# A change to a kernel

A Trainium2 kernel in raw Bass. Each change is traced through the code before it is run; then its result is given, and at the end why.

## The inputs

From the reference program:

~~~python
kernel_name = 'mk_decoder_postln_d1_seqx_r8_991e30'
~~~

The reference program's inputs, by name, type and shape:

~~~text
x: float32 [64, 128, 128]
ctx_768: float32 [64, 77, 96]
mask_BxS2_bf1: bool [64, 77]
L0_attn_W_qkv: float32 [128, 384]
L0_attn_b_qkv: float32 [384]
L0_attn_W_proj: float32 [128, 128]
L0_attn_b_proj: float32 [128]
L0_xattn_Wq: float32 [128, 128]
L0_xattn_Wk: float32 [96, 128]
L0_xattn_Wv: float32 [96, 128]
L0_xattn_Wo: float32 [128, 128]
L0_ffn_phi_w: float32 [2048, 128]
L0_ffn_phi_b: float32 [2048]
L0_ffn_expert_w: float32 [64, 128, 128]
L0_ffn_expert_b: float32 [64, 128]
~~~

## The kernel

This version passes the check below. Parts that the changes do not touch are left out, as marked.

~~~python
from contextlib import ExitStack
import numpy as np
import concourse.bass as bass
from concourse import mybir
ALU = mybir.AluOpType
ACT = mybir.ActivationFunctionType
X = mybir.AxisListType.X
F32 = mybir.dt.float32
F32R = mybir.dt.float32r
F16 = mybir.dt.float16
BF16 = mybir.dt.bfloat16
U8 = mybir.dt.uint8
B, S, D = 64, 128, 128
TOKENS = B * S
J, JP, CD = 77, 78, 96
HEADS, HD = 16, 8
SCALE = float(HD) ** -0.5
# ... lines 18 to 30 left out
class Item:
    def __init__(self, i, c):
        self.known = isinstance(i, int)
        self.par = c % 2
# ... lines 35 to 40 left out
    def within(self, n):
        return not self.known or 0 <= self.n < n
    def after(self, per, c):
        return self.n * per + c
    def turn(self, per, c):
        return self.half * per + c
def steps(eng, n, lag, step, ahead=0, unroll=4):
    lo = (lag + 3) // 2
    hi = lo + (n - ahead - 2 * lo) // unroll * (unroll // 2)
    for k in range(2 * lo):
        step(Item(k // 2, k % 2))
    with eng.Fori(0, (hi - lo) // (unroll // 2)) as i:
        for c in range(unroll):
            step(Item(i * (unroll // 2) + lo, c))
    for k in range(2 * hi, n + lag):
        step(Item(k // 2, k % 2))
def reach(eng, sem, value):
    if not isinstance(value, int) or value > 0:
        eng.wait_ge(sem, value)
class Store:
    def __init__(self, nc, ctx, stage):
        self.nc, self.ctx, self.stage = nc, ctx, stage
    def sb(self, name, shape, dt=F32):
        return self.ctx.enter_context(self.nc.sbuf_tensor(f"{self.stage}_{name}", shape, dt))
    def ps(self, name, shape, dt=F32):
        return self.ctx.enter_context(self.nc.psum_tensor(f"{self.stage}_{name}", shape, dt))
    def sem(self, name):
        return self.ctx.enter_context(self.nc.semaphore(f"{self.stage}_{name}"))
def setup(nc, io, w):
    with ExitStack() as ctx:
        st = Store(nc, ctx, "setup")
# ... lines 72 to 78 left out
        pa = st.ps("pa", [128, 512])
        pb = st.ps("pb", [128, 512])
# ... lines 81 to 83 left out
        loads = [(wT, io["w_qkvT"].rearrange("(c e) d -> e c d", c=3)), (wproj, io["w_proj"]), (bqkv, io["b_qkv"]),
                 (bproj, io["b_proj"]), (w.consts, io["consts"])]
        cross_loads = [(w.xq, io["xq"]), (w.xk, io["xk"]), (w.xv, io["xv"]), (w.xo, io["xo"])]
        @block.sync
        def _(sync):
# ... lines 89 to 91 left out
            for p in ROWS:
                sync.dma_start(w.mask[p:p + 1, :], io["mask"]).then_inc(w.mask_loaded, 16)
        @block.scalar
        def _(act):
# ... lines 96 to 98 left out
            act.activation(warm[:], ones[:, 0:1], ACT.Exp)
        @block.vector
        def _(dve):
            dve.memset(ones[:], 1.0).then_inc(rep, 1)
            dve.memset(w.mask[:].bitcast(mybir.dt.uint32), 0).then_inc(mask_clear, 1)
            dve.memset(w.neg_half[:], -0.5)
            dve.memset(w.eps[:], EPS)
            dve.memset(w.ones16[:], 1.0)
            dve.wait_ge(loaded, 16 * len(loads))
            dve.wait_ge(rep, 1)
            for n, c in enumerate((0, 2)):
                dve.tensor_scalar(brep[:, n, :], ones[:], bqkv[:, c:c + 1], None, ALU.mult).then_inc(rep, 1)
            dve.tensor_copy(w.ident16[:], w.ident)
            dve.tensor_scalar(w.neg_ident[:], w.ident, -1.0, None, ALU.mult)
            dve.wait_ge(cross_loaded, 16 * len(cross_loads))
# ... lines 114 to 122 stand in the diff
        def _(pe):
            pe.wait_ge(loaded, 16 * len(loads))
            pe.wait_ge(rep, 3)
            pe.matmul(pa[:, 0:128], wT[:, 0, :], wT[:, 1, :], start=True, stop=True)
            pe.matmul(pa[:, 128:256], wT[:, 2, :], wproj[:], start=True, stop=True)
            pe.matmul(pb[:, 0:1], wT[:, 1, :], bqkv[:, 0:1], start=True, stop=True)
            pe.matmul(pb[:, 1:2], wT[:, 0, :], bqkv[:, 1:2], start=True, stop=True)
            pe.matmul(pb[:, 2:3], brep[:, 0, :], bqkv[:, 1:2], start=True, stop=True)
            pe.matmul(pb[:, 128:256], brep[:, 1, :], wproj[:], start=True, stop=False)
            pe.matmul(pb[:, 128:256], ones[0:1, :], bproj[:], start=False, stop=True).then_inc(folded, 1)
def attention(nc, io, w):
    GB = 4
    GROUPS = B // GB
    x_in = io["x"].rearrange("(q b s) d -> q s b d", q=4, s=S)
    with ExitStack() as ctx:
# ... lines 138 to 144 stand in the diff
        f2 = [st.sb(f"f2{i}", [128, 512]) for i in range(2)]
        mx = st.sb("mx", [128, GB])
        nb = [st.sb(f"nb{i}", [128, GB]) for i in range(2)]
        pr = [st.sb(f"pr{i}", [128, 512]) for i in range(2)]
        sums = [st.sb(f"sums{i}", [128, GB]) for i in range(2)]
        pT = [st.sb(f"pT{i}", [128, 512]) for i in range(2)]
        rinv = st.sb("rinv", [128, GB])
        y = [st.sb(f"y{i}", [128, GB, 128]) for i in range(2)]
        stats = st.sb("stats", [128, GB, 6])
# ... lines 154 to 369 stand in the diff
    with ExitStack() as ctx:
        st = Store(nc, ctx, "cross")
        cg = [st.sb(f"cg{i}", [CD, 2 * JP]) for i in range(2)]
        qkh = [st.sb(f"qkh{i}", [128, 256 + 2 * JP], F32R) for i in range(2)]
        qkl = [st.sb(f"qkl{i}", [128, 256 + 2 * JP], F32R) for i in range(2)]
        fp = [st.sb(f"fp{i}", [128, 2, JP], BF16) for i in range(2)]
        kbh = [st.sb(f"kbh{i}", [128, 2, 4, JP], F32R) for i in range(2)]
        kbl = [st.sb(f"kbl{i}", [128, 2, 4, JP], F32R) for i in range(2)]
        v32 = st.sb("v32", [J, 256])
        vr = [st.sb(f"vr{i}", [J, 256]) for i in range(2)]
        vs = [st.sb(f"vs{i}", [J, 2, HEADS, 3, 9], BF16) for i in range(2)]
        mx = [st.sb(f"mx{i}", [128, 2, 4], F32R) for i in range(2)]
# ... lines 382 to 391 left out
        stats = st.sb("stats", [128, 6])
        mv = [st.sb(f"mv{i}", [128, 2]) for i in range(2)]
        veps = st.sb("veps", [128, 1])
        rstd = [st.sb(f"rstd{i}", [128, 1]) for i in range(2)]
        xp = [st.sb(f"xp{i}", [128, 128]) for i in range(2)]
        psL = [st.ps(f"L{i}", [128, 2, 512]) for i in range(2)]
        psTh = st.ps("Th", [J, 8, 128], F16)
        psTl = st.ps("Tl", [J, 8, 128], F16)
# ... lines 400 to 403 left out
        (qk_made, qkh_ready, qkl_ready, kbh_ready, kbl_ready, v_made, v32_ready, high_ready, rest_ready, mid_ready,
         last_ready, vs_ready) = (
            st.sem(n) for n in ("qk_made", "qkh_ready", "qkl_ready", "kbh_ready", "kbl_ready", "v_made", "v32_ready",
                                "high_ready", "rest_ready", "mid_ready", "last_ready", "vs_ready"))
        s_made, mx_ready, shifted, ph_ready, p32_ready, pl_ready, t_made, pTh_ready, pTl_ready, av_made = (
            st.sem(n) for n in ("s_made", "mx_ready", "shifted", "ph_ready", "p32_ready", "pl_ready", "t_made",
                                "pTh_ready", "pTl_ready", "av_made"))
        o_sum, o_rec, on_ready, oT_made, oT_ready, pj_made, y_done, st_done, mv_ready, ve_done, rstd_ready, x2_ready, xT_made, xh_ready, xl_ready = (
# ... lines 412 to 422 left out
        def _(sync):
            sync.dma_start(w.phi[:], io["phi"].rearrange("(c r) d -> r c d", r=128)).then_inc(w.phi_loaded, 16)
            sync.dma_start(w.bias[:], io["phi_b"]).then_inc(w.phi_loaded, 16)
            def step(r):
                if r.within(PAIRS):
                    reach(sync, v_made, r.after(1, -1))
                    sync.dma_start(cg[r.par][:], io["ctxT"][:, bass.ds(r.n * 2 * JP, 2 * JP)])\
                        .then_inc(c_loaded[r.par], 16)
            steps(sync, PAIRS, 0, step)
        @block.tensor
        def _(pe):
            pe.wait_ge(consts_set, 1)
            def queries_keys(r, _):
                pe.wait_ge(c_loaded[r.par], r.turn(16, 16))
                pe.matmul(psM[:, QUERY], w.xqs[:], w.x1T[:, bass.ds(r.n * 256, 256)], start=True, stop=True)
                pe.matmul(psM[:, KEY], w.xk[:], cg[r.par][:], start=True, stop=True).then_inc(qk_made, 1)
            def own_values(r, _):
# ... lines 440 to 442 left out
                ins.then_inc(v_made, 1)
            def turn_out(r, b):
                pe.wait_ge(on_ready, r.after(2, b + 1))
                pe.transpose(psM[:, 0:128], on[:], w.ident).then_inc(oT_made, 1)
# ... lines 447 to 449 left out
            def turn_x2(r, b):
                pe.wait_ge(x2_ready, r.after(2, b + 1))
                pe.transpose(psM[:, 0:128], xp[b][:], w.ident).then_inc(xT_made, 1)
            USES = [(queries_keys, qkl_ready, 0, None), (project, y_done, 3, 1), (own_values, v32_ready, 0, None),
                    (turn_out, oT_ready, 2, 0), (project, y_done, 2, 0), (turn_x2, xl_ready, 3, 1),
                    (turn_x2, xl_ready, 2, 0), (turn_out, oT_ready, 2, 1)]
            def use_bank(k, n):
                make, _, lag, b = USES[n]
# ... lines 458 to 467 left out
            def scores(r, j):
# ... lines 469 to 484 left out
                ins.then_inc(s_made, 1)
            def shift(r, j):
# ... lines 487 to 492 left out
            def turn(r, j):
                pe.wait_ge(ph_ready, r.after(4, j + 1))
                pe.wait_ge(pl_ready, r.after(4, j + 1))
                reach(pe, pTh_ready, r.after(4, j))
                reach(pe, pTl_ready, r.after(4, j))
                for h in range(8):
                    c = slice(h % 4 * JP, h % 4 * JP + J)
                    pe.transpose(psTh[:, h, :], ph[j % 2][:, h // 4, c], w.ident16[:])
                    ins = pe.transpose(psTl[:, h, :], pl[j % 2][:, h // 4, c], w.ident16[:])
                ins.then_inc(t_made, 1)
# ... lines 503 to 516 left out
            def step(k):
                r = k - 1
                for j in range(4):
                    if r.within(PAIRS):
                        scores(r, j)
                    if j < 2:
                        use_bank(k, 2 * j)
                    r3, j3 = earlier(r, j, 3)
                    if r3.within(PAIRS):
                        values(r3, j3)
                    if j >= 2:
                        use_bank(k, 2 * j)
                    r2, j2 = earlier(r, j, 2)
                    if r2.within(PAIRS):
                        turn(r2, j2)
                    if r.within(PAIRS):
                        shift(r, j)
                    use_bank(k, 2 * j + 1)
            steps(pe, PAIRS, 3, step)
        @block.scalar
        def _(act):
            def keep_out(r, b):
                act.wait_ge(oT_made, r.after(2, b + 1))
                reach(act, pj_made, r.after(2, b))
                act.copy(oT[:], psM[:, 0:128]).then_inc(oT_ready, 1)
            def keep_high(r, b):
                act.wait_ge(xT_made, r.after(2, b + 1))
                act.copy(w.xh[:, bass.ds(r.n * 256 + b * 128, 128)], psM[:, 0:128]).then_inc(xh_ready, 1)
            def step(k):
                r = k - 1
                for j in range(4):
                    if j == 0 and k.within(PAIRS):
                        act.wait_ge(qk_made, k.after(1, 1))
                        reach(act, shifted, (k - 1).after(4, 0))
                        act.copy(qkh[k.par][:], psM[:, BOTH]).then_inc(qkh_ready, 1)
                    if j == 3 and k.within(PAIRS):
                        act.wait_ge(v32_ready, k.after(1, 1))
                        reach(act, av_made, (k - 1).after(4, 0))
                        act.copy(part(k, 0), as_heads(v32)).then_inc(high_ready, 1)
# ... lines 556 to 558 left out
                    if j == 1 and k.within(PAIRS):
                        act.wait_ge(v_made, k.after(1, 1))
                        reach(act, rest_ready, k.after(1, 0))
                        act.copy(v32[:], psM[0:J, 0:256]).then_inc(v32_ready, 1)
# ... lines 563 to 565 left out
                    if r2.within(PAIRS):
                        act.wait_ge(t_made, r2.after(4, j2 + 1))
                        reach(act, av_made, r2.after(4, j2 - 1))
                        act.copy(pTl[j % 2][:], psTl[:]).then_inc(pTl_ready, 1)
# ... lines 570 to 573 left out
                    if r.within(PAIRS):
# ... lines 575 to 577 left out
                        act.activation(ph[j % 2][:], psL[j % 2][:, :, 0:HW], ACT.Exp).then_inc(ph_ready, 1)
                        act.activation(p32[j % 2][:], psL[j % 2][:, :, 0:HW], ACT.Exp).then_inc(p32_ready, 1)
            steps(act, PAIRS, 3, step)
        @block.vector
        def _(dve):
# ... lines 583 to 593 left out
            def invert_sums(r, b):
                dve.wait_ge(o_sum, r.after(2, b + 1))
                reach(dve, on_ready, r.after(2, b))
                dve.reciprocal(orec[:], o9[:, :, 8]).then_inc(o_rec, 1)
            def divide(r, b):
                dve.wait_ge(o_rec, r.after(2, b + 1))
                reach(dve, oT_made, r.after(2, b))
                dve.tensor_tensor(on[:].rearrange("p (h e) -> p h e", h=HEADS), o9[:, :, 0:8],
                                  orec[:].unsqueeze(2).to_broadcast([128, HEADS, 8]), ALU.mult).then_inc(on_ready, 1)
# ... lines 603 to 606 left out
            def statistics(r, b):
                dve.wait_ge(y_done, r.after(2, b + 1))
                dve.bn_stats(stats[:], y[b][:]).then_inc(st_done, 1)
            def aggregate(r, b):
                dve.wait_ge(st_done, r.after(2, b + 1))
                dve.memset(w.scratch[:], 0.0)
                dve.bn_aggr(mv[b][:], stats[:]).then_inc(mv_ready, 1)
            def normalise(r, b):
                dve.wait_ge(rstd_ready, r.after(2, b + 1))
                reach(dve, xT_made, (r - 1).after(2, b + 1))
                dve.tensor_scalar(xp[b][:, 0:127], y[b][:, 0:127], mv[b][:, 0:1], rstd[b][:],
                                  ALU.subtract, ALU.mult).then_inc(x2_ready, 1)
# ... lines 619 to 621 left out
            def low_part(r, b):
                at = bass.ds(r.n * 256 + b * 128, 128)
                dve.wait_ge(xh_ready, r.after(2, b + 1))
                dve.tensor_tensor(w.xl[:, at], psM[:, 0:128], w.xh[:, at], ALU.subtract).then_inc(xl_ready, 1)
            def step(k):
                r = k - 1
                for j in range(4):
                    if r.within(PAIRS):
                        dve.wait_ge(s_made, r.after(4, j + 1))
# ... lines 631 to 717 left out
        st = Store(nc, ctx, "prep")
# ... lines 719 to 753 left out
def gather_slots(nc, io, w, psX):
    TILES = TOKENS // 128
    with ExitStack() as ctx:
        st = Store(nc, ctx, "gather")
# ... lines 758 to 760 left out
        mx = [st.sb(f"mx{i}", [128, 2, 16], F32R) for i in range(2)]
        e = [st.sb(f"e{i}", [128, 2, 16, 32]) for i in range(2)]
        rsum = [st.sb(f"rsum{i}", [128, 32]) for i in range(2)]
        rinv = [st.sb(f"rinv{i}", [128, 32]) for i in range(2)]
# ... lines 765 to 783 left out
        def _(pe):
# ... lines 785 to 804 left out
            def shift(t, j):
                pe.wait_ge(mx_ready, t.after(2, j + 1))
                for i in range(2):
                    ins = pe.matmul(psL[j][:, i, :], w.neg_ident[:],
                                    mx[j][:, i, :].unsqueeze(2).to_broadcast([128, 16, 32]), start=False, stop=True,
                                    skip_group_check=True)
                ins.then_inc(shifted, 1)
            def step(t):
                for j in range(2):
                    if t.within(TILES):
                        logits(t, j)
                    t1, j1 = earlier(t, j, 1)
                    if t1.within(TILES):
                        shift(t1, j1)
                    if (t - 2).within(TILES):
                        gather(t - 2, j)
# ... lines 821 to 828 left out
            def step(t):
                for j in range(2):
                    if j == 0 and t.known and t.n == 0:
                        copies(t)
                    tu, ju = earlier(t, j, 1)
                    if tu.within(TILES):
                        act.wait_ge(shifted, tu.after(2, ju + 1))
                        reach(act, d_ready, tu.after(2, ju - 1))
                        act.activation(e[ju][:], psL[ju][:].rearrange("p i (n s) -> p i n s", n=16), ACT.Exp)\
                            .then_inc(e_ready, 1)
                    tp = t - 1
                    if j == 1 and tp.within(TILES):
                        reach(act, x_made, tp.after(2, -2))
                        act.copy(x2h[tp.par][:], w.xres[:, bass.ds(tp.n * 128, 128)])
                        act.copy(x2[tp.par][:], w.xres[:, bass.ds(tp.n * 128, 128)]).then_inc(x2_ready, 1)
                    if j == 0 and (t + 1).within(TILES):
                        copies(t + 1)
                    if tp.within(TILES):
                        act.wait_ge(d_ready, tp.after(2, j + 1))
                        reach(act, x_made, tp.after(2, j - 1))
                        act.copy(dh[j][:], dd[tp.par][j][:, 0, :]).then_inc(dh_ready, 1)
# ... lines 850 to 852 left out
            def step(t):
                for j in range(2):
                    if t.within(TILES):
                        dve.wait_ge(l_made, t.after(2, j + 1))
                        reach(dve, shifted, t.after(2, j - 1))
                        dve.tensor_reduce(mx[j][:], psL[j][:].rearrange("p i (n s) -> p i n s", n=16), X, ALU.max)\
                            .then_inc(mx_ready, 1)
                    tu, ju = earlier(t, j, 1)
                    if tu.within(TILES):
                        dve.wait_ge(e_ready, tu.after(2, ju + 1))
                        reach(dve, rinv_ready, tu.after(2, ju - 1))
                        dve.tensor_reduce(rsum[ju][:].rearrange("p (i n) -> p i n", i=2), e[ju][:], X, ALU.add)\
                            .then_inc(sum_done, 1)
                        dve.wait_ge(sum_done, tu.after(2, ju + 1))
                        reach(dve, d_ready, tu.after(2, ju - 1))
                        dve.reciprocal(rinv[ju][:], rsum[ju][:]).then_inc(rinv_ready, 1)
                    tp = t - 1
                    if j == 1 and tp.within(TILES):
                        dve.wait_ge(x2_ready, tp.after(1, 1))
                        reach(dve, x_made, tp.after(2, -2))
                        dve.tensor_tensor(x2l[tp.par][:], x2[tp.par][:], x2h[tp.par][:], ALU.subtract)\
                            .then_inc(x2l_ready, 1)
# ... lines 875 to 877 left out
            def step(t):
                for j in range(2):
                    t3, j3 = earlier(t, j, 3)
                    if t3.within(TILES):
                        pool.wait_ge(dh_ready, t3.after(2, j3 + 1))
                        reach(pool, x_made, t3.after(2, j3 - 1))
                        pool.tensor_tensor(dl[j3][:], dd[t3.par][j3][:, 0, :], dh[j3][:], ALU.subtract)\
                            .then_inc(dl_ready, 1)
                    tu, ju = earlier(t, j, 1)
                    if tu.within(TILES):
                        pool.wait_ge(rinv_ready, tu.after(2, ju + 1))
                        reach(pool, d_read, tu.after(2, ju - 3))
                        reach(pool, dl_ready, tu.after(2, ju - 3))
                        pool.tensor_tensor(
                            dd[tu.par][ju][:].rearrange("p i (n s) -> p i n s", n=16), e[ju][:],
                            rinv[ju][:].rearrange("p (i n) -> p i n", i=2).unsqueeze(3).to_broadcast([128, 2, 16, 32]),
                            ALU.mult).then_inc(d_ready, 1)
            steps(pool, TILES, 2, step)
def run_experts(nc, w, psX):
    with ExitStack() as ctx:
        st = Store(nc, ctx, "expert")
        xt = st.sb("xt", [128, 4, 512])
        stats = st.sb("stats", [128, 16, 6])
        mv = st.sb("mv", [128, 16, 2])
        veps = st.sb("veps", [128, 16])
        rstd = st.sb("rstd", [128, 16])
# ... lines 904 to 908 left out
        psT = st.ps("T", [128, 16, 128])
# ... lines 910 to 917 left out
        def _(dve):
# ... lines 919 to 942 left out
            for c in range(4):
                dve.wait_ge(yT_made, c + 1)
                bias = w.beT[:, 16 * c:16 * c + 16].unsqueeze(1).unsqueeze(3).to_broadcast([128, 4, 16, 8])
# ... lines 946 to 1014 left out
def mix_slots(nc, w, out):
    TILES = TOKENS // 256
    with ExitStack() as ctx:
        st = Store(nc, ctx, "mix")
# ... lines 1019 to 1026 left out
        rinv = [st.sb(f"rinv{i}", [128, 256]) for i in range(2)]
# ... lines 1028 to 1030 left out
        stats = st.sb("stats", [128, 2, 6])
        mv = [st.sb(f"mv{i}", [128, 2, 2]) for i in range(2)]
        veps = st.sb("veps", [128, 2])
        rstd = [st.sb(f"rstd{i}", [128, 2]) for i in range(2)]
# ... lines 1035 to 1037 left out
        psR = st.ps("R", [128, 512])
# ... lines 1039 to 1045 left out
        yT_ready, f_made, y_done, st_done, mv_ready, ve_done, rstd_ready, res_ready = (
            st.sem(n) for n in ("yT_ready", "f_made", "y_done", "st_done", "mv_ready", "ve_done", "rstd_ready",
# ... lines 1048 to 1054 left out
            def step(k):
                t = k - 3
                if t.within(TILES):
                    sync.wait_ge(res_ready, t.after(1, 1))
                    sync.dma_start(out[bass.ds(t.n * 256, 256), :].rearrange("(b s) d -> s b d", b=2), res[t.par][:])\
                        .then_inc(stored[t.par], 16)
# ... lines 1061 to 1064 left out
        def _(pe):
# ... lines 1066 to 1075 left out
            def shift(t, j):
# ... lines 1077 to 1143 left out
        def _(act):
            def step(k):
                for j in range(4):
                    t = k - 2
                    if j == 0 and t.within(TILES):
                        act.wait_ge(y_made, t.after(4, 4))
                        reach(act, f_made, t.after(1, 0))
                        act.copy(yT[:], psY[:]).then_inc(yT_ready, 1)
                    t1, j1 = earlier(k, j, 1)
                    t3, j3 = earlier(k, j, 3)
                    if t1.within(TILES):
                        act.wait_ge(m8_ready, t1.after(4, j1 + 1))
                        reach(act, shifted, t1.after(4, j1 - 1))
                        act.copy(me[j1 % 2][:], m8[:].unsqueeze(2).to_broadcast([128, 2, 16, 8])).then_inc(me_ready, 1)
                    if t3.within(TILES):
                        act.wait_ge(r8_ready, t3.after(4, j3 + 1))
                        reach(act, r_made, t3.after(4, j3 - 1))
                        act.copy(re[j3 % 2][:], r8[:].unsqueeze(2).to_broadcast([128, 2, 16, 8])).then_inc(re_ready, 1)
# ... lines 1162 to 1166 left out
                    if t3.within(TILES):
                        act.wait_ge(r_made, t3.after(4, j3 + 1))
                        reach(act, c_ready, t3.after(4, j3 - 1))
                        act.copy(rinv[j3 % 2][:], psR[:, 0:256]).then_inc(rinv_ready, 1)
            steps(act, TILES, 2, step)
        @block.vector
        def _(dve):
            def add_residual(t):
                dve.wait_ge(f_made, t.after(1, 1))
                reach(dve, res_ready, t.after(1, -1))
                dve.tensor_tensor(y[t.par][:], psF[:], w.xres[:, bass.ds(t.n * 256, 256)]
                                  .rearrange("s (b d) -> s b d", b=2), ALU.add).then_inc(y_done, 1)
            def statistics(t):
# ... lines 1180 to 1187 left out
                ins.then_inc(mv_ready, 1)
            def normalise(t):
                dve.wait_ge(rstd_ready, t.after(1, 1))
                if not (t.known and t.n < 2):
                    dve.wait_ge(stored[t.par], t.turn(16, 0))
# ... lines 1193 to 1196 left out
            def step(k):
                for j in range(4):
# ... lines 1199 to 1223 left out
                    if t2.within(TILES):
# ... lines 1225 to 1229 left out
                        dve.reciprocal(r8[:], s8[:]).then_inc(r8_ready, 1)
            steps(dve, TILES, 3, step)
        @block.gpsimd
        def _(pool):
            def step(k):
                for j in range(4):
                    t3, j3 = earlier(k, j, 3)
                    if t3.within(TILES):
                        pool.wait_ge(rinv_ready, t3.after(4, j3 + 1))
                        reach(pool, y_made, t3.after(4, j3 - 3))
                        pool.tensor_tensor(cc[j3][:], e[j3][:],
                                           rinv[j3 % 2][:].unsqueeze(1).to_broadcast([128, 4, 256]), ALU.mult)\
                            .then_inc(c_ready, 1)
                    t = k - 2
                    if j == 2 and t.within(TILES):
                        pool.wait_ge(mv_ready, t.after(1, 1))
                        pool.tensor_tensor(veps[:], mv[t.par][:, :, 1], w.eps[:, 0:2], ALU.add).then_inc(ve_done, 1)
                        pool.wait_ge(ve_done, t.after(1, 1))
                        pool.tensor_tensor(rstd[t.par][:], veps[:], w.neg_half[:, 0:2], ALU.pow).then_inc(rstd_ready, 1)
            steps(pool, TILES, 3, step)
class Weights:
    pass
def decoder_block(nc, io, out):
    with ExitStack() as ctx:
        st = Store(nc, ctx, "kept")
        w = Weights()
        w.xres = st.sb("xres", [128, TOKENS])
# ... lines 1257 to 1259 left out
        w.ident = w.consts[:, C_IDENT:C_HEAD]
        w.head = w.consts[:, C_HEAD:C_END]
        w.ident16 = st.sb("ident16", [128, 128], F16)
        w.neg_ident = st.sb("neg_ident", [128, 128], F32R)
        w.neg_half = st.sb("neg_half", [128, 16])
        w.eps = st.sb("eps", [128, 16])
        w.scratch = st.sb("scratch", [128, 1])
        w.mask_loaded = st.sem("mask_loaded")
        w.phi_loaded, w.we_loaded, w.be_loaded = (st.sem(n) for n in ("phi_loaded", "we_loaded", "be_loaded"))
        w.phi = st.sb("phi", [128, 16, 128])
        w.bias = st.sb("bias", [128, 16])
# ... lines 1271 to 1278 stand in the diff
            w.fill = sf.sb("fill", [128, B * JP], BF16)
            w.ones16 = sf.sb("ones16", [128, 128], BF16)
            setup(nc, io, w)
            attention(nc, io, w)
            attend_context(nc, io, w)
        w.yk = w.phi
        w.w2h, w.w2l = st.sb("w2h", [128, NP], F32R), st.sb("w2l", [128, NP], F32R)
        with ExitStack() as banks:
            sl = Store(nc, banks, "slots")
            psX = sl.ps("X", [128, 4, 512])
            w.we = sl.sb("we", [128, EXPERTS, 128])
            w.beT = sl.sb("beT", [128, EXPERTS])
            with ExitStack() as second:
# ... lines 1292 to 1294 left out
                gather_slots(nc, io, w, psX)
            run_experts(nc, w, psX)
        mix_slots(nc, w, out)
def kernel(**inputs):
# ... lines 1299 to 1304 left out
    host = {
        "x": x, "xT": x.T, "ctxT": context.reshape(B * JP, CD).T, "mask": get("mask_BxS2_bf1").reshape(1, B * J),
        "w_qkvT": get("L0_attn_W_qkv").T, "b_qkv": get("L0_attn_b_qkv").reshape(3, D).T,
# ... lines 1308 to 1314 left out
    arrays, io = {}, {}
    for name, a in host.items():
        a = np.ascontiguousarray(a)
        arrays[f"in_{name}"] = a
        io[name] = nc.dram_tensor(f"in_{name}", a.shape, mybir.dt.from_np(a.dtype), kind="ExternalInput").ap()
# ... lines 1320 to 1323 left out
~~~

## The check

Each version is built for the chip and then run in the instruction-level simulator with its race detector on. The run must end, and the outputs must be finite and agree with the reference within bounds. A version can fail by a data race, a semaphore race, a deadlock, NaN or inf, wrong values, a read of memory that it has not written, or a refusal by the build. The simulator fills memory that was never written with NaN and refuses most reads of bytes that still belong to an earlier tile.

## Change 1, to the kernel above

~~~diff
--- before.py
+++ after.py
@@ -114,9 +114,9 @@
             dve.tensor_scalar(w.xqs[:], w.xq[:], SCALE, None, ALU.mult)
             dve.wait_ge(folded, 1)
             dve.tensor_copy(w.m[:], pa[:, 0:128])
-            dve.tensor_copy(w.w2[:], pa[:, 128:256])
+            dve.tensor_copy(w.w2a[:, 0:128], pa[:, 128:256])
             dve.tensor_copy(w.cvec[:], pb[:, 0:1])
-            dve.tensor_copy(w.avec[:], pb[:, 1:2])
+            dve.tensor_copy(w.w2a[:, 128:129], pb[:, 1:2])
             dve.tensor_copy(w.beta[:], pb[:, 2:3])
             dve.tensor_copy(w.b2[:], pb[:, 128:256]).then_inc(evac, 1)
         @block.tensor
@@ -138,7 +138,7 @@
         st = Store(nc, ctx, "attn")
         xTg = [st.sb(f"xTg{i}", [128, GB * 128]) for i in range(2)]
         uT = st.sb("uT", [128, 512])
-        vp = [st.sb(f"vp{i}", [128, 512]) for i in range(2)]
+        vp = [st.sb(f"vp{i}", [128, GB, 128]) for i in range(3)]
         rb = st.sb("rb", [128, GB])
         a = [st.sb(f"a{i}", [128, 512]) for i in range(2)]
         band = [st.sb(f"band{i}", [128, 512]) for i in range(6)]
@@ -154,216 +154,191 @@
         mv = [st.sb(f"mv{i}", [128, GB, 2]) for i in range(2)]
         veps = st.sb("veps", [128, GB])
         rstd = [st.sb(f"rstd{i}", [128, GB]) for i in range(2)]
-        x1 = [st.sb(f"x1{i}", [128, GB * 128]) for i in range(2)]
-        psU, psV, psR, psS, psT, psO, psX = (st.ps(n, [128, 512]) for n in ("U", "V", "R", "S", "T", "O", "X"))
+        shift = [st.sb(f"shift{i}", [128, GB]) for i in range(2)]
+        psU, psS, psT, psO, psX = (st.ps(n, [128, 512]) for n in ("U", "S", "T", "O", "X"))
+        psV = st.ps("V", [128, 2, 512])
+        V = psV[:, :, 0:258].rearrange("p i (b e) -> p i b e", b=2)
         xT_loaded = [st.sem("xT_loaded0"), st.sem("xT_loaded1")]
         x_loaded = [st.sem(f"x_loaded{q}") for q in range(4)]
         (u_made, v_made, s_made, uT_ready, v_ready, rb_ready, a_ready, f_ready, p_ready, pT_made, pT_ready,
-         o_made, mv_ready, rstd_ready, x1_ready, x1T_made, x1T_kept, x1_kept, low_ready, band_done, f2_done,
+         o_made, mv_ready, rstd_ready, shift_ready, x1_ready, x1T_made, x1T_kept, low_ready, band_done, f2_done,
          mx_done, y_chain, pool_chain) = (
             st.sem(n) for n in ("u_made", "v_made", "s_made", "uT_ready", "v_ready", "rb_ready", "a_ready",
                                 "f_ready", "p_ready", "pT_made", "pT_ready", "o_made", "mv_ready",
-                                "rstd_ready", "x1_ready", "x1T_made", "x1T_kept", "x1_kept", "low_ready",
+                                "rstd_ready", "shift_ready", "x1_ready", "x1T_made", "x1T_kept", "low_ready",
                                 "band_done", "f2_done", "mx_done", "y_chain", "pool_chain"))
         block = ctx.enter_context(nc.Block())
+        def residual(g):
+            return slice(g * 512, (g + 1) * 512)
+        def groups(k, lag):
+            return [k - lag] if 0 <= k - lag < GROUPS else []
+        STEPS = range(GROUPS + 4)
         @block.gpsimd
         def _(pool):
             for q in range(4):
                 pool.dma_start(w.xres[:, q * 2048:(q + 1) * 2048].rearrange("s (b d) -> s b d", d=D), x_in[q])\
                     .then_inc(x_loaded[q], 16)
-            def step(k):
-                g = k - 1
-                if g.within(GROUPS):
-                    pool.wait_ge(band_done, g.after(3, 1))
+            for k in STEPS:
+                for g in groups(k, 1):
+                    pool.wait_ge(band_done, 3 * g + 1)
                     pool.tensor_tensor(band[4][:], band[1][:], band[2][:], ALU.add).then_inc(low_ready, 1)
-                g = k - 3
-                if g.within(GROUPS):
-                    pool.wait_ge(x1_ready, g.after(1, 1))
-                    pool.tensor_copy(w.xres[:, bass.ds(g.n * 512, 512)], x1[g.par][:]).then_inc(x1_kept, 1)
-                g = k - 2
-                if g.within(GROUPS):
-                    pool.wait_ge(mv_ready, g.after(1, 1))
-                    pool.tensor_tensor(veps[:], mv[g.par][:, :, 1], w.eps[:, 0:GB], ALU.add).then_inc(pool_chain, 1)
-                    pool.wait_ge(pool_chain, g.after(1, 1))
-                    pool.tensor_tensor(rstd[g.par][:], veps[:], w.neg_half[:, 0:GB], ALU.pow).then_inc(rstd_ready, 1)
-            steps(pool, GROUPS, 3, step)
+                for g in groups(k, 2):
+                    pool.wait_ge(mv_ready, g + 1)
+                    pool.tensor_tensor(veps[:], mv[g % 2][:, :, 1], w.eps[:, 0:GB], ALU.add).then_inc(pool_chain, 1)
+                    pool.wait_ge(pool_chain, g + 1)
+                    reach(pool, x1_ready, g - 1)
+                    pool.tensor_tensor(rstd[g % 2][:], veps[:], w.neg_half[:, 0:GB], ALU.pow).then_inc(rstd_ready, 1)
         @block.sync
         def _(sync):
-            def step(g):
-                if not g.within(GROUPS):
-                    return
-                reach(sync, s_made, g.after(1, -1))
-                sync.dma_start(xTg[g.par][:], io["xT"][:, bass.ds(g.n * 512, 512)]).then_inc(xT_loaded[g.par], 16)
-            steps(sync, GROUPS, 0, step)
+            for g in range(GROUPS):
+                reach(sync, s_made, g - 1)
+                sync.dma_start(xTg[g % 2][:], io["xT"][:, residual(g)]).then_inc(xT_loaded[g % 2], 16)
         @block.tensor
         def _(pe):
-            def step(k):
-                g = k
-                if g.within(GROUPS):
-                    pe.wait_ge(xT_loaded[g.par], g.turn(16, 16))
-                    reach(pe, uT_ready, g.after(1, 0))
-                    pe.matmul(psU[:], w.m[:], xTg[g.par][:], start=True, stop=True).then_inc(u_made, 1)
-                    reach(pe, v_ready, g.after(1, 0))
-                    reach(pe, rb_ready, g.after(1, 0))
+            for k in STEPS:
+                for g in groups(k, 0):
+                    pe.wait_ge(xT_loaded[g % 2], 16 * (g // 2 + 1))
+                    reach(pe, uT_ready, g)
+                    pe.matmul(psU[:], w.m[:], xTg[g % 2][:], start=True, stop=True).then_inc(u_made, 1)
+                    reach(pe, v_ready, g)
+                    reach(pe, rb_ready, g)
                     for b in range(GB):
-                        xb = xTg[g.par][:, b * 128:(b + 1) * 128]
-                        pe.matmul(psV[:, b * 128:(b + 1) * 128], xb, w.w2[:], start=True, stop=True)
-                        ins = pe.matmul(psR[:, b:b + 1], xb, w.avec[:], start=True, stop=True)
+                        ins = pe.matmul(V[:, b // 2, b % 2, :], xTg[g % 2][:, b * 128:(b + 1) * 128], w.w2a[:],
+                                        start=True, stop=True, skip_group_check=True)
                     ins.then_inc(v_made, 1)
-                g = k - 2
-                if g.within(GROUPS):
-                    pe.wait_ge(p_ready, g.after(1, 1))
-                    reach(pe, pT_ready, g.after(1, 0))
+                for g in groups(k, 2):
+                    pe.wait_ge(p_ready, g + 1)
+                    reach(pe, pT_ready, g)
                     for b in range(GB):
                         c = slice(b * 128, (b + 1) * 128)
-                        ins = pe.transpose(psT[:, c], pr[g.par][:, c], w.ident)
+                        ins = pe.transpose(psT[:, c], pr[g % 2][:, c], w.ident)
                     ins.then_inc(pT_made, 1)
-                    pe.wait_ge(pT_ready, g.after(1, 1))
-                    reach(pe, mv_ready, g.after(1, 0))
+                for g in groups(k, 0):
+                    pe.wait_ge(uT_ready, g + 1)
+                    reach(pe, a_ready, g)
                     for b in range(GB):
                         c = slice(b * 128, (b + 1) * 128)
-                        ins = pe.matmul(psO[:, c], pT[g.par][:, c], vp[g.par][:, c], start=True, stop=True)
-                    ins.then_inc(o_made, 1)
-                g = k
-                if g.within(GROUPS):
-                    pe.wait_ge(uT_ready, g.after(1, 1))
-                    reach(pe, a_ready, g.after(1, 0))
+                        ins = pe.matmul(psS[:, c], uT[:, c], xTg[g % 2][:, c], start=True, stop=True)
+                    ins.then_inc(s_made, 1)
+                for g in groups(k, 2):
+                    pe.wait_ge(pT_ready, g + 1)
+                    pe.wait_ge(v_ready, g + 1)
+                    reach(pe, mv_ready, g)
                     for b in range(GB):
                         c = slice(b * 128, (b + 1) * 128)
-                        ins = pe.matmul(psS[:, c], uT[:, c], xTg[g.par][:, c], start=True, stop=True)
-                    ins.then_inc(s_made, 1)
-                g = k - 3
-                if g.within(GROUPS):
-                    pe.wait_ge(x1_ready, g.after(1, 1))
-                    reach(pe, x1T_kept, g.after(1, 0))
+                        ins = pe.matmul(psO[:, c], pT[g % 2][:, c], vp[g % 3][:, b, :], start=True, stop=True)
+                    ins.then_inc(o_made, 1)
+                for g in groups(k, 3):
+                    pe.wait_ge(x1_ready, g + 1)
+                    reach(pe, x1T_kept, g)
                     for b in range(GB):
                         c = slice(b * 128, (b + 1) * 128)
-                        ins = pe.transpose(psX[:, c], x1[g.par][:, c], w.ident)
+                        ins = pe.transpose(psX[:, c], w.xres[:, residual(g)][:, c], w.ident)
                     ins.then_inc(x1T_made, 1)
-            steps(pe, GROUPS, 3, step)
         @block.scalar
         def _(act):
-            def step(k):
-                g = k
-                if g.within(GROUPS):
-                    act.wait_ge(u_made, g.after(1, 1))
-                    reach(act, s_made, g.after(1, 0))
+            for k in STEPS:
+                for g in groups(k, 0):
+                    act.wait_ge(u_made, g + 1)
+                    reach(act, s_made, g)
                     act.activation(uT[:], psU[:], ACT.Identity, bias=w.cvec[:]).then_inc(uT_ready, 1)
-                g = k - 2
-                if g.within(GROUPS):
-                    act.wait_ge(pT_made, g.after(1, 1))
-                    reach(act, o_made, g.after(1, -1))
-                    act.copy(pT[g.par][:], psT[:]).then_inc(pT_ready, 1)
-                g = k
-                if g.within(GROUPS):
-                    act.wait_ge(rb_ready, g.after(1, 1))
-                    act.wait_ge(s_made, g.after(1, 1))
-                    reach(act, f_ready, g.after(1, -1))
+                for g in groups(k, 3):
+                    act.wait_ge(shift_ready, g + 1)
+                    for b in range(GB):
+                        ins = act.activation(w.xres[:, residual(g)][:, b * 128:(b + 1) * 128], y[g % 2][:, b, :],
+                                             ACT.Identity, bias=shift[g % 2][:, b:b + 1], scale=rstd[g % 2][:, b:b + 1])
+                    ins.then_inc(x1_ready, 1)
+                for g in groups(k, 2):
+                    act.wait_ge(pT_made, g + 1)
+                    reach(act, o_made, g - 1)
+                    act.copy(pT[g % 2][:], psT[:]).then_inc(pT_ready, 1)
+                for g in groups(k, 4):
+                    act.wait_ge(x1T_made, g + 1)
+                    act.copy(w.x1T[:, residual(g)], psX[:]).then_inc(x1T_kept, 1)
+                for g in groups(k, 0):
+                    act.wait_ge(rb_ready, g + 1)
+                    act.wait_ge(s_made, g + 1)
+                    reach(act, f_ready, g - 1)
                     for b in range(GB):
                         c = slice(b * 128, (b + 1) * 128)
-                        ins = act.activation(a[g.par][:, c], psS[:, c], ACT.Identity, bias=rb[:, b:b + 1],
-                                             scale=SCALE)
+                        ins = act.activation(a[g % 2][:, c], psS[:, c], ACT.Identity, bias=rb[:, b:b + 1], scale=SCALE)
                     ins.then_inc(a_ready, 1)
-                g = k - 1
-                if g.within(GROUPS):
-                    act.wait_ge(f_ready, g.after(1, 1))
-                    reach(act, pT_made, g.after(1, -1))
-                    reach(act, mv_ready, g.after(1, -1))
+                for g in groups(k, 1):
+                    act.wait_ge(f_ready, g + 1)
+                    reach(act, pT_made, g - 1)
+                    reach(act, mv_ready, g - 1)
                     for b in range(GB):
                         c = slice(b * 128, (b + 1) * 128)
-                        ins = act.activation(pr[g.par][:, c], f2[g.par][:, c], ACT.Exp, bias=nb[g.par][:, b:b + 1],
-                                             scale=0.5, accum_out=sums[g.par][:, b:b + 1])
+                        ins = act.activation(pr[g % 2][:, c], f2[g % 2][:, c], ACT.Exp, bias=nb[g % 2][:, b:b + 1],
+                                             scale=0.5, accum_out=sums[g % 2][:, b:b + 1])
                     ins.then_inc(p_ready, 1)
-                g = k - 3
-                if g.within(GROUPS):
-                    act.wait_ge(x1T_made, g.after(1, 1))
-                    act.copy(w.x1T[:, bass.ds(g.n * 512, 512)], psX[:]).then_inc(x1T_kept, 1)
-            steps(act, GROUPS, 3, step)
         @block.vector
         def _(dve):
             dve.wait_ge(w.mask_loaded, 16 * len(ROWS))
             dve.memset(w.fill[:].rearrange("a (b t) -> a b t", t=JP)[:, :, J], -FILL)
             dve.tensor_scalar(w.fill[:].rearrange("a (b t) -> a b t", t=JP)[:, :, 0:J],
                               w.mask[:].rearrange("a (b t) -> a b t", t=J), 1.0, FILL, ALU.subtract, ALU.mult)
-            def step(k):
-                g = k - 1
-                if g.within(GROUPS):
-                    dve.wait_ge(a_ready, g.after(1, 1))
-                    reach(dve, f_ready, g.after(1, 0))
-                    av = a[g.par][:]
+            for k in STEPS:
+                for g in groups(k, 1):
+                    dve.wait_ge(a_ready, g + 1)
+                    reach(dve, f_ready, g)
+                    av = a[g % 2][:]
                     dve.tensor_scalar(band[0][:], av, T_095, 2.0, ALU.is_gt, ALU.add)
                     dve.tensor_scalar(band[1][:], av, T_025, -1.4, ALU.is_lt, ALU.mult)
                     dve.tensor_scalar(band[2][:], av, T_01, -0.4, ALU.is_lt, ALU.mult).then_inc(band_done, 1)
-                g = k - 3
-                if g.within(GROUPS):
-                    dve.wait_ge(rstd_ready, g.after(1, 1))
-                    reach(dve, x1T_kept, g.after(1, -1))
-                    reach(dve, x1_kept, g.after(1, -1))
+                for g in groups(k, 0):
+                    dve.wait_ge(v_made, g + 1)
+                    reach(dve, a_ready, g)
+                    dve.tensor_scalar(rb[:].rearrange("p (i b) -> p i b", i=2), V[:, :, :, 128], w.beta[:], SCALE,
+                                      ALU.add, ALU.mult).then_inc(rb_ready, 1)
+                    reach(dve, o_made, g - 2)
+                    dve.tensor_tensor(vp[g % 3][:].rearrange("p (i b) e -> p i b e", i=2), V[:, :, :, 0:128],
+                                      w.b2[:].unsqueeze(1).unsqueeze(1).to_broadcast([128, 2, 2, 128]), ALU.add)\
+                       .then_inc(v_ready, 1)
+                for g in groups(k, 2):
+                    if g == 0:
+                        for q in range(4):
+                            dve.wait_ge(x_loaded[q], 16)
+                    dve.wait_ge(p_ready, g + 1)
+                    reach(dve, mv_ready, g)
+                    dve.reciprocal(rinv[:], sums[g % 2][:]).then_inc(y_chain, 1)
+                    dve.wait_ge(o_made, g + 1)
+                    dve.wait_ge(y_chain, 3 * g + 1)
+                    reach(dve, x1_ready, g - 1)
                     for b in range(GB):
-                        ins = dve.tensor_scalar(x1[g.par][:, b * 128:(b + 1) * 128], y[g.par][:, b, :],
-                                                mv[g.par][:, b, 0:1], rstd[g.par][:, b:b + 1],
-                                                ALU.subtract, ALU.mult)
-                    ins.then_inc(x1_ready, 1)
-                g = k - 1
-                if g.within(GROUPS):
-                    dve.wait_ge(band_done, g.after(3, 1))
+                        c = slice(b * 128, (b + 1) * 128)
+                        ins = dve.scalar_tensor_tensor(out=y[g % 2][:, b, :], in0=psO[:, c], scalar=rinv[:, b:b + 1],
+                                                       in1=w.xres[:, residual(g)][:, c], op0=ALU.mult, op1=ALU.add)
+                    ins.then_inc(y_chain, 1)
+                    dve.wait_ge(y_chain, 3 * g + 2)
+                    for b in range(GB):
+                        ins = dve.bn_stats(stats[:, b, :], y[g % 2][:, b, :])
+                    ins.then_inc(y_chain, 1)
+                    dve.wait_ge(y_chain, 3 * g + 3)
+                    dve.memset(w.scratch[:], 0.0)
+                    for b in range(GB):
+                        ins = dve.bn_aggr(mv[g % 2][:, b, :], stats[:, b, :])
+                    ins.then_inc(mv_ready, 1)
+                for g in groups(k, 1):
                     dve.scalar_tensor_tensor(out=band[3][:], in0=av, scalar=T_085, in1=band[0][:],
                                              op0=ALU.is_gt, op1=ALU.add).then_inc(band_done, 1)
-                g = k
-                if g.within(GROUPS):
-                    dve.wait_ge(v_made, g.after(1, 1))
-                    reach(dve, a_ready, g.after(1, 0))
-                    dve.tensor_scalar(rb[:], psR[:, 0:GB], w.beta[:], SCALE, ALU.add, ALU.mult).then_inc(rb_ready, 1)
-                g = k - 1
-                if g.within(GROUPS):
-                    dve.wait_ge(band_done, g.after(3, 2))
-                    dve.wait_ge(low_ready, g.after(1, 1))
+                    dve.wait_ge(band_done, 3 * g + 2)
+                    dve.wait_ge(low_ready, g + 1)
                     dve.tensor_tensor(band[5][:], band[4][:], band[3][:], ALU.add).then_inc(band_done, 1)
-                    dve.wait_ge(band_done, g.after(3, 3))
-                    reach(dve, p_ready, g.after(1, -1))
-                    dve.tensor_tensor(f2[g.par][:], band[5][:], av, ALU.mult).then_inc(f2_done, 1)
-                    dve.wait_ge(f2_done, g.after(1, 1))
-                    dve.tensor_reduce(mx[:], f2[g.par][:].rearrange("p (b t) -> p b t", b=GB), X, ALU.max)\
+                    dve.wait_ge(band_done, 3 * g + 3)
+                    reach(dve, p_ready, g - 1)
+                    dve.tensor_tensor(f2[g % 2][:], band[5][:], av, ALU.mult).then_inc(f2_done, 1)
+                    dve.wait_ge(f2_done, g + 1)
+                    dve.tensor_reduce(mx[:], f2[g % 2][:].rearrange("p (b t) -> p b t", b=GB), X, ALU.max)\
                        .then_inc(mx_done, 1)
-                g = k - 2
-                if g.within(GROUPS):
-                    dve.wait_ge(p_ready, g.after(1, 1))
-                    reach(dve, mv_ready, g.after(1, 0))
-                    dve.reciprocal(rinv[:], sums[g.par][:]).then_inc(y_chain, 1)
-                g = k - 1
-                if g.within(GROUPS):
-                    dve.wait_ge(mx_done, g.after(1, 1))
-                    dve.tensor_scalar(nb[g.par][:], mx[:], -0.5, None, ALU.mult).then_inc(f_ready, 1)
-                g = k
-                if g.within(GROUPS):
-                    reach(dve, o_made, g.after(1, -1))
-                    dve.tensor_tensor(vp[g.par][:].rearrange("p (b e) -> p b e", b=GB),
-                                      psV[:].rearrange("p (b e) -> p b e", b=GB),
-                                      w.b2[:].unsqueeze(1).to_broadcast([128, GB, 128]), ALU.add).then_inc(v_ready, 1)
-                g = k - 2
-                if g.within(GROUPS):
-                    if g.known and g.n == 0:
-                        for q in range(4):
-                            dve.wait_ge(x_loaded[q], 16)
-                    dve.wait_ge(o_made, g.after(1, 1))
-                    dve.wait_ge(y_chain, g.after(3, 1))
-                    reach(dve, x1_ready, g.after(1, -1))
-                    for b in range(GB):
-                        c = slice(b * 128, (b + 1) * 128)
-                        ins = dve.scalar_tensor_tensor(out=y[g.par][:, b, :], in0=psO[:, c], scalar=rinv[:, b:b + 1],
-                                                       in1=w.xres[:, bass.ds(g.n * 512 + b * 128, 128)],
-                                                       op0=ALU.mult, op1=ALU.add)
-                    ins.then_inc(y_chain, 1)
-                    dve.wait_ge(y_chain, g.after(3, 2))
-                    for b in range(GB):
-                        ins = dve.bn_stats(stats[:, b, :], y[g.par][:, b, :])
-                    ins.then_inc(y_chain, 1)
-                    dve.wait_ge(y_chain, g.after(3, 3))
-                    dve.memset(w.scratch[:], 0.0)
-                    for b in range(GB):
-                        ins = dve.bn_aggr(mv[g.par][:, b, :], stats[:, b, :])
-                    ins.then_inc(mv_ready, 1)
-            steps(dve, GROUPS, 3, step)
+                for g in groups(k, 2):
+                    dve.wait_ge(rstd_ready, g + 1)
+                    reach(dve, x1_ready, g - 1)
+                    dve.scalar_tensor_tensor(out=shift[g % 2][:], in0=mv[g % 2][:, :, 0], scalar=-1.0,
+                                             in1=rstd[g % 2][:], op0=ALU.mult, op1=ALU.mult).then_inc(shift_ready, 1)
+                for g in groups(k, 1):
+                    dve.wait_ge(mx_done, g + 1)
+                    dve.tensor_scalar(nb[g % 2][:], mx[:], -0.5, None, ALU.mult).then_inc(f_ready, 1)
 def attend_context(nc, io, w):
     PAIRS = B // 2
     HW = 4 * JP
@@ -1271,8 +1246,8 @@
         with ExitStack() as first:
             sf = Store(nc, first, "first")
             w.x1T = sf.sb("x1T", [128, TOKENS])
-            w.m, w.w2, w.b2 = sf.sb("m", [128, 128]), sf.sb("w2", [128, 128]), sf.sb("b2", [128, 128])
-            w.cvec, w.avec, w.beta = sf.sb("cvec", [128, 1]), sf.sb("avec", [128, 1]), sf.sb("beta", [128, 1])
+            w.m, w.w2a, w.b2 = sf.sb("m", [128, 128]), sf.sb("w2a", [128, 129]), sf.sb("b2", [128, 128])
+            w.cvec, w.beta = sf.sb("cvec", [128, 1]), sf.sb("beta", [128, 1])
             w.xq, w.xqs, w.xo = sf.sb("xq", [128, 128]), sf.sb("xqs", [128, 128]), sf.sb("xo", [128, 128])
             w.xk, w.xv = sf.sb("xk", [CD, 128]), sf.sb("xv", [CD, 128])
             w.mask = sf.sb("mask", [128, B * J], U8)
~~~

### Trace

1. The hunks, in order.
 - Setup evacuation: `w.w2` and `w.avec` become columns 0:128 and 128 of `w.w2a`.
 - Buffers: `vp` goes from two to three, shaped `[128, GB, 128]`.
 - PSUM and semaphores: `x1` goes, `shift` comes. `psV` becomes `[128, 2, 512]` viewed as `V`, `psR` goes, `x1_kept` becomes `shift_ready`.
 - Loops: `Fori` steps become a Python loop over `STEPS`, 20 trips.
 - Pool drops the copy into `xres`. PE merges the V and R matmuls and reorders. ACT writes x1 into `w.xres`. DVE computes `shift` and is reordered, with some waits moved or dropped.
 - Declarations: `w2a` is `[128, 129]`.

2. Is `w2a` fully written before PE reads it? `w.w2a[:, 0:128]` comes from `pa` and `w.w2a[:, 128:129]` from `pb[:, 1:2]`, both before the `evac` increment, in the setup stage. All 129 columns are covered, and no printed line still reads `w.w2` or `w.avec`. SBUF loses two `x1` buffers (4 KiB) and gains one `vp` (2 KiB), so space shrinks.

3. PSUM: U, S, T, O, X take five banks and V two, seven of eight. Block b goes to bank b//2, columns (b%2)*129 up to 258, so no matmul crosses a bank. Does the second `start=True` in a bank damage the first block? The Trainium skill's PSUM page says that the flag clears bits, not data, and each matmul here is a complete group, so the data stands.

4. Operand shapes. `V[:, :, :, 128]` is [128,2,2], matching `rb` viewed as `p i b`. `V[:, :, :, 0:128]` is [128,2,2,128], matching the `vp` view and the broadcast `b2`. Only one input is in PSUM. Three free dimensions also occur in the passing `dd` product. ACT takes `bias` and `scale` as [128,1] columns, which its engine allows. The algebra is y*rstd + (-mean*rstd), the former normalisation.

5. Deadlock, by trips.
 - k=0: U(0), V(0), ACT uT(0), S(0), DVE rb(0), `a(0)`.
 - k=1: U(1) needs `uT_ready`, `v_ready`, `rb_ready` at 1. DVE runs bands(0), rb(1), band3(0), band5(0), nb(0), giving `f_ready` 1 for pr(0).
 - k=2: T(0) needs `p_ready` 1. S(2) needs `uT_ready` 3 and `a_ready` 2. O(0) follows, needing pT(0), which ACT issues before a(2). DVE y(0) then gets `o_made` 1. Pool's low(1) needs `band_done` 4, given early in that trip, so rstd(0) is reached and shift(0) proceeds.
 - k=3: ACT x1(0) has `shift_ready` 1; PE X(0) gets `x1_ready` 1.
 - k=4: keep(0) has `x1T_made` 1, and X(1) needs `x1T_kept` 1, which arrives.
 - k=19: keep(15) runs last. No cycle appears.

6. Reuse of the new buffers.
 - vp(g) replaces vp(g-3); `reach(dve, o_made, g - 2)` means O(g-3) is finished.
 - y(g) replaces y(g-2); `x1_ready` at g-1 covers x1(g-2). `shift` and `rstd` carry the same bound.
 - mv(g) overwrites mv(g-2); DVE already waited for `rstd_ready` g-1 in shift(g-2), so pool's read is over.
 - V(g) waits for `v_ready` and `rb_ready` at g. These close.

7. Is `w.xres` overwritten too early? ACT writes group g after `shift_ready` g+1. That follows `rstd_ready`, `mv_ready` and hence DVE's residual read of group g, and DVE waited for all four `x_loaded` at g=0. PE transposes after `x1_ready`. Closed.

8. The DVE bands. Removed waits: `dve.wait_ge(band_done, g.after(3, 1))` stood before the `band[3]` operation. In the new text the second `groups(k, 1)` loop begins directly with `dve.scalar_tensor_tensor(out=band[3][:], ... in1=band[0][:]`. `band[0]` is written by DVE in the first loop, and `band[2]` carries the `band_done` increment. Does another wait stand between?

9. Middle trip k=2 or k=9: the `groups(k, 2)` block lies between. Its `dve.wait_ge(y_chain, 3 * g + 1)` is met by a reciprocal issued after the bands on the same in-order engine, and the `mv_ready`-related chain follows. That orders `band[0]` before `band[3]`. For k=16 (g=15), group 14 supplies the same wait.

10. Trip k=1: `groups(1, 2)` is empty, since 1-2 is negative. The waits after bands(0) are then `v_made` ≥ 2, `a_ready` ≥ 1, and `o_made` with value -1, which `reach` skips. `v_made` 2 comes from V(1), which waited for `v_ready` 1 and `rb_ready` 1, both from trip 0. `a_ready` 1 is already met before the bands. None depends on band(0). So `band[3]` of group 0 reads `band[0]` with no semaphore after its write.

11. Does same-engine order close that? Between the two stand `band[1]`, `band[2]`, rb(1) and vp(1). The Trainium skill's VectorE page says that the drain does not make a same-engine read-after-write safe, and that AWS's compiler wants a semaphore; it also reports that one intervening operation removed the stale data in its measurement. The values may therefore be right on silicon. But the check runs a race detector, which looks for ordering. In setup, `dve.memset(ones[:], 1.0).then_inc(rep, 1)` is followed by four memsets and still `dve.wait_ge(rep, 1)` before `ones` is read. `gather_slots` even guards a DVE overwrite against its own reciprocal with `reach(dve, rinv_ready, ...)`. Intervening instructions are not used as an ordering there.

12. The remaining DVE reads of DVE data keep waits: `band_done` 3g+2 before `band[5]`, 3g+3 before `f2`, `f2_done`, `mx_done`, and the three `y_chain` values. `shift` reads `mv` behind `rstd_ready`, which follows `mv_ready`. `band[3]` overwrite is guarded by `f_ready` g.

13. Weighing: counts, banks, values and buffer rotation all hold. The one gap is the `band[0]` read at k=1, present on every schedule because no wait in that trip depends on the band write. The forecast is a data race reported on `band[0]`, early in attention. The remaining doubt is whether the detector accepts four intervening operations as an order.

Verdict before the run: it fails with a data race (chance of passing: 22 in 100).

### Result

The version failed with a data race.

~~~text
RaceCondition: Single-core race (core 0)
READ(attn_band0) without proper synchronization with prior op WRITE(attn_band0) which is DVE instruction #21, but this READ is only synchronized with DVE instructions through #20.
Prior Instruction I-1240 : DVE TensorScalarPtr wait:S[attn_a_ready]>=1 out=[dt.float32@attn_band0_set:[[512, 128], [1, 512]]] in=[dt.float32@attn_a0_set:[[512, 128], [1, 512]], 2.944438934326172, 2] op0=AluOpType.is_gt reverse0=False op1=AluOpType.add reverse1=False apply_transpose=False is_tensor_scalar_addr=False is_scalar_tensor_tensor=False is_tensor_tensor_scan=False negate_second_output=False 
Current Instruction I-1247 : DVE TensorScalarPtr out=[dt.float32@attn_band3_set:[[512, 128], [1, 512]]] in=[dt.float32@attn_a0_set:[[512, 128], [1, 512]], 1.7346010208129883, dt.float32@attn_band0_set:[[512, 128], [1, 512]]] op0=AluOpType.is_gt reverse0=False op1=AluOpType.add reverse1=False apply_transpose=False is_tensor_scalar_addr=False is_scalar_tensor_tensor=True is_tensor_tensor_scan=False negate_second_output=False  update:S[attn_band_done]++1
~~~

## Trying a fix

Step 10 found it: I-1247 is `band[3]` of group 0 reading `attn_band0`, written by I-1240, DVE #21. The read is covered only through #20, `vp` of group 0 in queue order. The repair restores the removed `band_done` wait; no other printed read lost its guard.

~~~diff
--- before.py
+++ after.py
@@ -321,4 +321,5 @@
                     ins.then_inc(mv_ready, 1)
                 for g in groups(k, 1):
+                    dve.wait_ge(band_done, 3 * g + 1)
                     dve.scalar_tensor_tensor(out=band[3][:], in0=av, scalar=T_085, in1=band[0][:],
                                              op0=ALU.is_gt, op1=ALU.add).then_inc(band_done, 1)
~~~

The count 3g+1 is posted by `band[2]`, which follows `band[0]` on the same queue, so the read is ordered in every trip. That instruction is already issued before the wait, so no deadlock can come from it, and no count changes. The remaining risk is a second race hidden in the later trips, around `shift`, `mv` or `w.xres`, or a numerical bound; recounting those waits shows each one closed. Chance of passing: 90 in 100.

The patched version passed the check.

The run confirms that the restored `band_done` wait closes the reported pair and that the check finds no second fault behind it; the patched version was not run on a chip. The patch cures the fault and keeps the whole change. The same wait directly behind the `band[2]` operation would also order the read, but it would hold rb and vp back too.

## Why change 1 failed

The deciding rule behind the message is that a DVE read of what DVE wrote needs a wait covering the write, or an explicit drain between the two. In the passing kernel `dve.wait_ge(band_done, g.after(3, 1))` supplied it on every trip; after the change only the `y_chain` wait did, and only from k=2.

The VectorE page likewise says the automatic drain after each DVE operation does not make such a read safe, but measured that one intervening DVE operation removes the staleness. Four stand here, so on that measurement only the checker objects; this kernel was not run on a chip.

The trace in hindsight. Step 10 decided it, after step 8 found the dropped wait.

Step 13 is too wide: "no wait in that trip depends on the band write". None before the `band[3]` operation does; after it, the waits for `band_done` 2 and 3 and `low_ready` 1 all do. Step 1 says the steps "become a Python loop over `STEPS`, 20 trips"; sync instead runs `for g in range(GROUPS)`, 16 trips. Step 5 gives the `v_ready` and `rb_ready` waits to U(1); in the code they stand after the U matmul and before V(1), and U(1) waits only for `xT_loaded` and `uT_ready`, which leaves the step's conclusion unchanged.

Step 13's doubt is settled: the detector does not take four intervening operations as an order. The patched version supports the closures of steps 2 to 7 in the simulator only.

To carry over. When the semaphore wait of a same-engine consumer is dropped, check that another wait covers the write on every trip, above all on the first and last trips of the pipeline, where the block that holds such a wait may be empty. In this check, other operations standing between a DVE write and its DVE read do not replace the wait.
